# A change to a kernel

A Trainium2 kernel in raw Bass. Each change is traced through the code before it is run; then its result is given, and at the end why.

## The inputs

From the reference program:

~~~python
kernel_name = 'mk_decoder_postln_d2_seqx_r8_01f5c1'
~~~

The reference program's inputs, by name, type and shape:

~~~text
x: float32 [32, 128, 128]
ctx_1024: float32 [32, 128, 128]
L0_attn_Wq: float32 [24, 128]
L0_attn_Wk: float32 [24, 128]
L0_attn_Wv: float32 [128, 128]
L0_attn_Wo: float32 [128, 128]
L0_attn_scale: float32 []
L0_xattn_ln_gamma: float32 [128]
L0_xattn_ln_beta: float32 [128]
L0_xattn_w_q: float32 [128, 1024]
L0_xattn_w_kv: float32 [128, 2048]
L0_xattn_w_out: float32 [1024, 128]
L0_xattn_b_out: float32 [128]
L0_xattn_gate: float32 [1]
L0_ffn_router_w: float32 [128, 8]
L0_ffn_gate_proj: float32 [8, 128, 352]
L0_ffn_up_proj: float32 [8, 128, 352]
L0_ffn_down_proj: float32 [8, 352, 128]
L1_attn_W_in: float32 [400, 128]
L1_attn_conv_w: float32 [384, 4]
L1_attn_conv_b: float32 [384]
L1_attn_A_param: float32 [16]
L1_attn_dt_bias: float32 [16]
L1_attn_W_out: float32 [128, 128]
L1_xattn_Wq_c: float32 [128, 128]
L1_xattn_bq_c: float32 [128]
L1_xattn_Wk_s: float32 [128, 128]
L1_xattn_bk_s: float32 [128]
L1_xattn_Wv_s: float32 [128, 128]
L1_xattn_bv_s: float32 [128]
L1_xattn_Wq_s: float32 [128, 128]
L1_xattn_bq_s: float32 [128]
L1_xattn_Wk_c: float32 [128, 128]
L1_xattn_bk_c: float32 [128]
L1_xattn_Wv_c: float32 [128, 128]
L1_xattn_bv_c: float32 [128]
L1_xattn_Wg: float32 [128, 256]
L1_xattn_bg: float32 [128]
L1_ffn_Wr: float32 [128, 8]
L1_ffn_br: float32 [8]
L1_ffn_W1: float32 [8, 128, 512]
L1_ffn_b1: float32 [8, 512]
L1_ffn_W2: float32 [8, 512, 128]
L1_ffn_b2: float32 [8, 128]
~~~

## The kernel

This version passes the check below. Parts that the changes do not touch are left out, as marked.

~~~python
from contextlib import ExitStack
import numpy as np
import concourse.bass as bass
from concourse import mybir
F32 = mybir.dt.float32
F32R = mybir.dt.float32r
BF16 = mybir.dt.bfloat16
I32 = mybir.dt.int32
U32 = mybir.dt.uint32
ALU = mybir.AluOpType
ACT = mybir.ActivationFunctionType
AX = mybir.AxisListType
NB = 32
HB = 16
NT = 39
EPS = 1e-5
NEG = -1e38
WE = 1152
WF = 1030
# ... lines 20 to 63 left out
class Prog:
# ... lines 65 to 68 left out
    def add(self, eng, fn, wait, inc, step=1):
        waits = []
        for t in wait:
            if t is not None and self.seen.get((eng, t[0]), 0) < t[1]:
                self.seen[(eng, t[0])] = t[1]
                waits.append(t)
        if inc is not None:
            inc = (inc.split(".")[0] if step == 1 else inc) + "." + eng
        if inc is not None and inc not in self.sems:
            self.sems[inc] = self.ctx.enter_context(self.nc.semaphore(inc.replace(".", "_")))
            self.count[inc] = 0
        self.q[eng].append((waits, fn, inc, step))
        if inc is None:
            return None
        self.count[inc] += step
        return (inc, self.count[inc])
    def play(self, eng, e):
        for waits, fn, inc, step in self.q[eng]:
            for n, v in waits:
                e.wait_ge(self.sems[n], v)
# ... lines 89 to 95 stand in the diff
            return P.add("pe", lambda e: e.matmul(o, lhsT, rhs, start=start, stop=stop,
                                                  skip_group_check=True), wait, inc)
        def tp(o, i, wait=(), inc=None):
            return P.add("pe", lambda e: e.transpose(o, i, ident), wait, inc)
        def tt(o, x, y, op, wait=(), inc=None, eng="dve"):
            return P.add(eng, lambda e: e.tensor_tensor(o, x, y, op), wait, inc)
        def ts(o, x, s1, s2, op0, op1=None, wait=(), inc=None, eng="dve"):
            if op1 is None:
                return P.add(eng, lambda e: e.tensor_scalar(o, x, s1, None, op0), wait, inc)
            return P.add(eng, lambda e: e.tensor_scalar(o, x, s1, s2, op0, op1), wait, inc)
        def stt(o, x, s, y, op0, op1, wait=(), inc=None):
            return P.add("dve", lambda e: e.scalar_tensor_tensor(out=o, in0=x, scalar=s, in1=y, op0=op0, op1=op1),
                         wait, inc)
        def red(o, x, op, wait=(), inc=None, neg=False):
            return P.add("dve", lambda e: e.tensor_reduce(o, x, AX.X, op, negate=neg), wait, inc)
        def scan(o, x, y, wait=(), inc=None):
            return P.add("dve", lambda e: e.tensor_tensor_scan(o, x, y, 0.0, ALU.mult, ALU.add), wait, inc)
        def cp(o, x, wait=(), inc=None, eng="dve"):
            if eng == "act":
                return P.add("act", lambda e: e.activation(o, x, ACT.Copy), wait, inc)
            return P.add(eng, lambda e: e.tensor_copy(o, x), wait, inc)
        def rcp(o, x, wait=(), inc=None):
            return P.add("dve", lambda e: e.reciprocal(o, x), wait, inc)
        def act(o, x, f, wait=(), inc=None, bias=0.0, scale=1.0, accum=None):
            if accum is None:
                return P.add("act", lambda e: e.activation(o, x, f, bias=bias, scale=scale), wait, inc)
            return P.add("act", lambda e: e.activation(o, x, f, bias=bias, scale=scale, accum_out=accum), wait, inc)
        def fill(o, v, wait=(), inc=None, eng="dve"):
            return P.add(eng, lambda e: e.memset(o, v), wait, inc)
        def dma(o, x, wait=(), inc=None, eng="sp"):
            return P.add(eng, lambda e: e.dma_start(o, x), wait, inc, 16)
        top = [nc.sbuf_base + (-nc.sbuf_base) % 64]
        def at(name, cols, dt=F32, off=None):
            size = cols * (2 if dt == BF16 else 4)
            size += -size % 64
            if off is None:
                off = top[0]
                top[0] += size
            return nc.alloc_sbuf_tensor_at(name, [128, cols], dt, offset=off)
# ... lines 135 to 138 left out
        X = at("X", NB * 128)[:, :].rearrange("p (b c) -> p b c", b=NB)
        r0 = top[0]
# ... lines 141 to 150 left out
        r1 = region(8 * WE)
# ... lines 152 to 154 left out
        XR = [at(f"XR{i}", 512, F32R, off=r1 + 4096 + 2048 * i)[:, :].rearrange("p (k n) -> p k n", k=2) for i in range(2)]
        CR = [at(f"CR{i}", 512, F32R, off=r1 + 8192 + 2048 * i)[:, :].rearrange("p (k n) -> p k n", k=2) for i in range(2)]
        WCt = at("WCt", 8 * WE, off=r1)[:, :]
# ... lines 158 to 162 left out
        WFt = at("WFt", 8 * WF, off=r2)[:, :]
        r3 = region(2048 + 1024 + 1024)
        AL = at("AL", 2048, F32R, off=r3)[:, :].rearrange("p (h c) -> p h c", h=16)
        WVB = at("WVB", 1024, off=r3 + 8192)[:, :]
        WVL = at("WVL", 1024, F32R, off=r3 + 8192)[:, :]
        WOB = at("WOB", 1024, off=r3 + 12288)[:, :].rearrange("p (k c) -> p k c", k=8)
        r4 = region(256 * 3 + 256 + 2 * 1024 + 4 * 256)
        WQA = at("WQA", 256, off=r4)[:, :].rearrange("p (t c) -> p t c", t=2)
        WKA = at("WKA", 256, off=r4 + 1024)[:, :].rearrange("p (t c) -> p t c", t=2)
        WVA = at("WVA", 256, off=r4 + 2048)[:, :]
        AHI = at("AHI", 2048, F32R, off=r4 + 8192)[:, :].rearrange("p (h c) -> p h c", h=16)
        WOA = at("WOA", 256, off=r4 + 3072)[:, :].rearrange("p (t c) -> p t c", t=2)
        QA = [at(f"QA{i}", 1024, F32R, off=r2 + 16384 + 4096 * i)[:, :].rearrange("p (t n) -> p t n", t=2) for i in range(2)]
        VA = [at(f"VA{i}", 256, off=r2 + 24576 + 1024 * i)[:, :] for i in range(4)]
# ... lines 177 to 182 stand in the diff
        SM = at("SM", 24)[:, :].rearrange("p (k j) -> p k j", k=6)
        MX = at("MX", 24)[:, :].rearrange("p (k j) -> p k j", k=6)
        RS = at("RS", 24)[:, :].rearrange("p (k j) -> p k j", k=6)
        ST = [at(f"ST{i}", 8)[:, :] for i in range(12)]
        MV = [at(f"MV{i}", 4)[:, :] for i in range(12)]
        XH = [at(f"XH{i}", 128)[:, :] for i in range(4)]
        SW = at("SW", 16)[:, :]
        o_bt = top[0]
        BT = at("BT", 128)[:, :]
        BTZ = at("BTZ", 128)[:, :]
        RTE = at("RTE", 360)[:, :]
        PS = [ctx.enter_context(nc.psum_tensor(f"bank{i}", [128, 512], F32)) for i in range(8)]
        bank = [t[:, :] for t in PS]
        rel = {}
        def last(key):
            return rel.get(key, [])
        WQR = at("WQR", 128, off=r3 + 12288)[:, :]
        t_kon0 = dma(KON[0:128, 0:C_N0], a["kon"][:, 0:C_N0], inc="ld.kon0", eng="act")
        t_par = dma(PAR[:, 0:S_N], a["par"], inc="ld.par")
        t_wqr = dma(WQR[0:24, :], a["wqr"], inc="ld.wqr")
        t_wk = dma(WKA, a["wk"], inc="ld.wk")
        t_kon1 = dma(KON[:, C_N0:C_N1], a["kon"][:, C_N0:C_N1], inc="ld.kon1", eng="act")
        t_wv = dma(WVA, a["wv"], inc="ld.wv", eng="act")
        t_xt, t_x = [], []
        for c in range(8):
            t_xt.append(dma(XT[:, 512 * c:512 * c + 512], a["xT"][:, 512 * c:512 * c + 512], inc=f"ld.xt{c}"))
            if c == 0:
                t_wo = dma(WOA, a["wo"], inc="ld.wo")
                t_bo = dma(BT, a["bo"], inc="ld.bo")
            t_x.append(dma(X[:, 4 * c:4 * c + 4, :], a["x"][:, 4 * c:4 * c + 4, :], inc=f"ld.x{c}"))
# ... lines 213 to 216 left out
        t_mf = stt(MF[0:24, :], KON[0:24, C_E:C_E + 256], PAR[0:24, S_SCALE:S_SCALE + 1],
                   KON[0:24, C_DD:C_DD + 256], ALU.mult, ALU.add, wait=[t_par, t_kon0], inc="A.mf")
        t = mm(bank[7][:, 0:256], WQR[0:24, :], MF[0:24, :], wait=[t_mf, t_wqr], inc="A.wq")
        t_wq = cp(WQA, bank[7][:, 0:256].rearrange("p (t c) -> p t c", t=2), wait=[t], inc="A.wqc")
        rel["Y"] = [t_wq]
        t_mfr = t
        cp(identb, ident, wait=[t_kon1], inc="k.bf")
# ... lines 224 to 227 left out
        def ln_stats(z, wait):
            k = nln[0] % 12
            nln[0] += 1
            t = P.add("dve", lambda e: e.bn_stats(ST[k][:, 0:6], z), list(wait) + last(("ln", k)), "ln.st")
            t = P.add("dve", lambda e: e.bn_aggr(MV[k][:, 0:2], ST[k][:, 0:6]), [t], "ln.ag")
            t = ts(MV[k][:, 2:3], MV[k][:, 1:2], EPS, None, ALU.add, wait=[t], inc="ln.ep")
            t = tt(MV[k][:, 3:4], MV[k][:, 2:3], SW[:, 0:1], ALU.pow, wait=[t, t_sw], inc="ln.pw", eng="pool")
            return k, t
        def ln_apply(o, z, st, wait, inc):
            k, t = st
            t = ts(o, z, MV[k][:, 0:1], MV[k][:, 3:4], ALU.subtract, ALU.mult, wait=list(wait) + [t], inc=inc)
# ... lines 239 to 393 left out
        tB = {}
# ... lines 395 to 432 left out
        NU = 2 * NB
# ... lines 434 to 443 left out
        for i in range(NA):
# ... lines 445 to 465 left out
            if i - 1 in sched:
                fn, c, t = sched[i - 1]
                (A_k2 if fn is A_k else A_q2)(c, t)
            if i in sched:
                fn, c, t = sched[i]
# ... lines 471 to 563 left out
        POS = [at(f"POS{h}", 32, I32, off=r4 + 5120 + 128 * h)[:, :].rearrange("p (k b) -> p k b", k=2)
               for h in range(2)]
        WR = [at(f"WR{h}", 32, off=r4 + 5376 + 128 * h)[:, :].rearrange("p (k b) -> p k b", k=2) for h in range(2)]
        TE = [at(f"TE{h}", 40, I32, off=r4 + 5632 + 192 * h)[:, :] for h in range(2)]
# ... lines 568 to 570 left out
        XS = [at(f"XS{k}", 128, off=r4 + 11264 + 512 * k)[:, :] for k in range(4)]
        YS = [at(f"YS{k}", 128, off=r4 + 13312 + 512 * k)[:, :] for k in range(4)]
        XST = [at(f"XST{k}", 128, off=r4 + 15360 + 512 * k)[:, :] for k in range(2)]
        NTI = at("NTI", 8, I32)[:, :]
        xs = [nc.dram_tensor(f"xs{h}", [NT * 128, 128], F32, kind="Internal").ap() for h in range(2)]
        ys = [nc.dram_tensor(f"ys{h}", [NT * 128, 128], F32, kind="Internal").ap() for h in range(2)]
# ... lines 577 to 579 left out
        tC = {}
        def route(h):
# ... lines 582 to 592 left out
            g = tt(t1, s, wide(m1), ALU.subtract, wait=[g], inc=n)
# ... lines 594 to 598 left out
            for oh, m, v in ((oh1, mp, mv), (oh2, m2, mv2)):
                src = p if oh is oh1 else t1
                if oh is oh2:
                    g = stt(RW[3], RW[1], -2.0, RW[0], ALU.mult, ALU.add, wait=[g], inc=n)
# ... lines 603 to 605 left out
                g = tt(t2, src, wide(m), ALU.is_equal, wait=[g], inc=n)
                yield
                g = tt(t2, t2, e8, ALU.mult, wait=[g], inc=n)
# ... lines 609 to 611 left out
                g = tt(oh, t2, wide(v), ALU.is_equal, wait=[g], inc=n)
                yield
            g = tt(MB, RW[1], RW[2], ALU.add, wait=[g], inc=n)
# ... lines 615 to 620 left out
            g = cp(excl, bank[m][:, 0:128], wait=[g, k], inc=n)
            g = cp(eb(cnt), bank[m][:, 128:256].rearrange("p (b e) -> p e b", e=8), wait=[g], inc=n)
            rel[("M", m)] = [g]
            yield
            g = tt(den, mp, m2, ALU.add, wait=[g], inc=n)
            g = rcp(RV[:, 6, :], den, wait=[g], inc=n)
            yield
            g = tt(WR[h][:, 0, :], mp, RV[:, 6, :], ALU.mult, wait=[g], inc=n)
            g = tt(WR[h][:, 1, :], m2, RV[:, 6, :], ALU.mult, wait=[g], inc=n)
# ... lines 630 to 632 left out
            g = tt(off, incl, cnt, ALU.subtract, wait=[g], inc=n)
            yield
            nt, tend, tst = (RV[:, k, 0:8] for k in (7, 8, 9))
            g = ts(NTI, eb(incl)[:, :, HB - 1], 127.0, None, ALU.add, wait=[g], inc=n)
            yield
            g = ts(NTI, NTI, 7, None, ALU.logical_shift_right, wait=[g], inc=n)
            g = cp(nt, NTI, wait=[g], inc=n)
            yield
            g = scan(tend, KON[:, C_ONE:C_ONE + 8], nt, wait=[g], inc=n)
            g = tt(tst, tend, nt, ALU.subtract, wait=[g], inc=n)
            yield
            g = ts(tst, tst, 128.0, None, ALU.mult, wait=[g], inc=n)
            g = tt(eb(off), eb(off), tst.unsqueeze(2).broadcast_to((128, 8, HB)), ALU.add, wait=[g], inc=n)
            yield
            g = tt(v3(excl), v3(excl), off.rearrange("p (e b) -> p b e", b=HB), ALU.add, wait=[g], inc=n)
            yield
            for k, oh in enumerate((oh1, oh2)):
                g = tt(t1, oh, v3(excl), ALU.mult, wait=[g], inc=n)
                yield
                g = red(RV[:, 10, :], t1, ALU.add, wait=[g], inc=n)
                g = cp(POS[h][:, k, :], RV[:, 10, :], wait=[g], inc=n)
                yield
            tC["pos", h] = g
            te = RTE[0:1, 0:NT * 8].rearrange("p (j e) -> p j e", e=8)
            g = tt(te, KON[0:1, C_J:C_J + NT].unsqueeze(2).broadcast_to((1, NT, 8)),
                   tend[0:1, :].unsqueeze(1).broadcast_to((1, NT, 8)), ALU.is_ge, wait=[g], inc=n)
            yield
            g = red(RTE[0:1, 320:320 + NT], te, ALU.add, wait=[g], inc=n)
            yield
            g = ts(TE[h][0:1, 0:NT], RTE[0:1, 320:320 + NT], 7.0, None, ALU.min, wait=[g], inc=n)
            tC["te", h] = g
            rel["route"] = [g]
            yield
        def scatter(h):
            for b in range(HB * h, HB * h + HB):
                for k in range(2):
                    idx = POS[h][:, k, b - HB * h:b - HB * h + 1]
                    tC["sc", h] = P.add("pool", lambda e, idx=idx, b=b: e.indirect_dma_start(
# ... lines 671 to 684 stand in the diff
                B_S(i)
            if 1 <= i <= NU:
                B_norm(i - 1)
            if i < NU:
                if i % 8 == 0 and i // 8 + 1 < NB // 2:
                    todo = jobs(i // 8 + 1)
                if i % 8 == 4 and i // 8 + 2 < NB // 2:
                    B_parts(i // 8 + 2)
                if i == NU - 8:
                    t_wc.append(dma(WCt[:, 0:3072], a["we"][:, 0:3072],
                                    wait=[r for k in range(2) for n in ("XR", "CR") for r in last((n, k))], inc="ld.wc1"))
                n = 2 if i % 2 == 0 else 1
                for _ in range(n):
                    if todo:
                        todo.pop(0)()
            if 2 <= i < NU + 2:
                B_T(i - 2)
            if 3 <= i < NU + 3:
                B_AV(i - 3)
            for fn, lag in ((B_route, 11), (B_tp, 10), (B_ln, 8), (B_out, 7)):
                j = i - lag
                if j >= 0 and j % 4 == 0 and j // 4 < NB:
                    fn(j // 4)
# ... lines 708 to 796 stand in the diff
                idx = POS[h][:, n, b - HB * h:b - HB * h + 1]
                g = P.add("pool", lambda e, idx=idx, n=n: e.indirect_dma_start(
                    GA[k][:, n, :], None, ys[h], bass.IndirectOffsetOnAxis(ap=idx, axis=0)),
                    [tC["ys", h, q] for q in range(4)] + last(("GA", k)), f"C.ga{k}", 16)
            return g
        def combine(b, g):
            h, k = b // HB, b % 4
            g = stt(X[:, b, :], GA[k][:, 0, :], WR[h][:, 0, b % HB:b % HB + 1], X[:, b, :], ALU.mult, ALU.add,
                    wait=[g], inc="C.z")
            g = stt(X[:, b, :], GA[k][:, 1, :], WR[h][:, 1, b % HB:b % HB + 1], X[:, b, :], ALU.mult, ALU.add,
                    wait=[g], inc="C.z")
            rel[("GA", k)] = [g]
            return ln_stats(X[:, b, :], [g])
        bg = steps([lambda: route(1), lambda: scatter(1)])
        CU = at("CU", 2048, off=r0)[:, :].rearrange("p (h l) -> p h l", h=16)
        XP = at("XP", 3 * 132, off=r0 + 8192)[:, :].rearrange("p (k s) -> p k s", k=3)
        CO = at("CO", 384, off=r0 + 9792)[:, :].rearrange("p (k s) -> p k s", k=3)
        XTK = at("XTK", 128, off=r0 + 11328)[:, :]
        CUT = at("CUT", 16, off=r0 + 11840)[:, :]
        WDT = at("WDT", 1024, off=r0 + 12288)[:, :].rearrange("p (b c) -> p b c", b=8)
        CM = at("CM", 2048, off=r2 + 33024)[:, :].rearrange("p (h l) -> p h l", h=16)
        X3T = [at(f"X3T{k}", 128, off=r2 + 41216 + 512 * k)[:, :] for k in range(4)]
        WIN = at("WIN", 384, off=r2 + 43264)[:, :].rearrange("p (k c) -> p k c", k=3)
        WOD = at("WOD", 128, off=r2 + 44800)[:, :]
        EL = PP[0:3]
        Y0 = at("Y0", 128, off=r2 + 47360)[:, :]
        Y0T = at("Y0T", 128, off=r2 + 47872)[:, :]
        RN = [at(f"RN{g}", 128, off=o_ot + 6144 + 512 * g)[:, :] for g in range(4)]
        DW = [at(f"DW{k}", 128, off=o_bt if k == 3 else None)[:, :] for k in range(4)]
        DO = [at(f"DO{k}", 256, off=r3 + 14336 + 1024 * k)[:, :].rearrange("p (j s) -> p j s", j=2) for k in range(2)]
# ... lines 827 to 837 stand in the diff
        def D_tp(b):
            m = m_bank()
            g = tp(bank[m][:, 0:128], X[:, b, :], wait=[tC["x3", b]] + last(("M", m)), inc="D.xt")
            g = cp(X3T[b % 4], bank[m][:, 0:128], wait=[g, tB["av_pe"]] + last(("X3T", b % 4)), inc="D.xtc", eng="act")
            rel[("M", m)] = [g]
            tD["x3t", b] = g
        def D_dt(b):
            g = mm(bank[0][:, 0:128], WDT[:, b % 8, :], X3T[b % 4], start=(b % 8 == 0), stop=(b % 8 == 7),
                   wait=[tD["x3t", b], t_wdt] + (last("DT") if b % 8 == 0 else []), inc="D.dt")
            rel[("X3T", b % 4)] = [g]
            tD["dt", b] = g
        def D_conv():
            m = m_bank()
            for k in range(3):
                g = mm(bank[m][:, 128 * k:128 * k + 128], WIN[:, k, :], X3T[0],
                       wait=([tD["x3t", 0], t_win] + last(("M", m))) if k == 0 else (), inc="D.in" if k == 2 else None)
            rel[("X3T", 0)] = [g]
            g = cp(XP[:, :, 3:131], bank[m][:, 0:384].rearrange("p (k s) -> p k s", k=3), wait=[g, t_xp], inc="S")
            rel[("M", m)] = [g]
            tD["conv"] = g
        def ssd():
            g = tD["conv"]
            for k in range(3):
                w = S_CW + 4 * k
                g = ts(CO[:, k, :], XP[:, k, 0:128], PAR[:, w:w + 1], PAR[:, S_CB + k:S_CB + k + 1], ALU.mult, ALU.add,
                       wait=[g, t_xp], inc="S")
                for i in range(1, 4):
                    g = stt(CO[:, k, :], XP[:, k, i:i + 128], PAR[:, w + i:w + i + 1], CO[:, k, :], ALU.mult, ALU.add,
                            wait=[g], inc="S")
                if k == 0:
                    c = tt(CM, CO[:, 0, :].unsqueeze(1).broadcast_to((128, 16, 128)),
                           KON[:, C_HM:C_HM + 16].unsqueeze(2).broadcast_to((128, 16, 128)), ALU.mult,
                           wait=[g, tB["av_pe"]], inc="S", eng="pool")
# ... lines 871 to 873 left out
            k = tp(bank[m][:, 0:128], CO[:, 2, :], wait=[g] + last(("M", m)), inc="S")
            k = cp(XTK, bank[m][:, 0:128], wait=[k], inc="S")
# ... lines 876 to 880 left out
            u = tt(CU[0:16, :, :], DW[2][0:16, :].unsqueeze(1).broadcast_to((16, 16, 128)),
                   KON[0:16, C_I16:C_I16 + 16].unsqueeze(2).broadcast_to((16, 16, 128)), ALU.mult,
                   wait=[tD["cum", 0], t_kon, t_cu] + b_end, inc="S")
# ... lines 884 to 886 left out
            q = ts(CUT, bank[m][:, 0:16], -1.0, None, ALU.mult, wait=[q], inc="S")
# ... lines 888 to 891 left out
            for n in range(6):
                if 2 <= n:
                    hg = n - 2
                    m = m_bank()
                    for j in range(4):
                        h = 4 * hg + j
                        y = mm(bank[m][:, 8 * j:8 * j + 8], EL[hg % 3][:, j, :], XTK[:, 8 * h:8 * h + 8],
                               wait=([w[hg], k] + last(("M", m))) if j == 0 else (), inc="S")
                    rel[("PP", hg % 3)] = [y]
                    y = cp(Y0[:, 32 * hg:32 * hg + 32], bank[m][:, 0:32], wait=[y, tB["av_pe"]], inc="S")
                    rel[("M", m)] = [y]
                if 1 <= n < 5:
                    hg = n - 1
                    m = m_bank()
                    x = mm(bank[m], CO[:, 1, :], CM[:, 4 * hg:4 * hg + 4, :], wait=[c, g] + last(("M", m)), inc="S")
                    w[hg] = tt(EL[hg % 3], EL[hg % 3], bank[m].rearrange("p (j l) -> p j l", j=4), ALU.mult,
                               wait=[x, d[hg]], inc="S")
                    rel[("M", m)] = [w[hg]]
                if n < 4:
                    m = m_bank()
                    mm(bank[m], identb, masksb, start=True, stop=False, wait=[t_bf2] + last(("M", m)))
                    x = mm(bank[m], ones, CU[:, 4 * n:4 * n + 4, :], start=False, stop=True, wait=[u], inc="S")
# ... lines 914 to 925 left out
        def dgroup(g):
# ... lines 927 to 939 left out
            x = act(DW[0], DW[2], ACT.Exp, scale=-1.0, wait=[x], inc=n)
            yield
            rel["DW2"] = [x]
            x = scan(DW[3], ones, DW[0], wait=[x, tA["xb", NB - 1]], inc=n)
            yield
            x = tt(DW[1], DW[1], DW[3], ALU.mult, wait=[x, y], inc=n)
            x = rcp(RN[g], DW[1], wait=[x, tB["y_pe"]], inc=n)
# ... lines 947 to 949 left out
        def front(bs):
            st = {}
            n = len(bs)
            for i in range(n + 8):
# ... lines 954 to 962 left out
                if 7 <= i < n + 7:
# ... lines 964 to 968 left out
                    if b % 8 == 7:
                        tD["dtb", b // 8] = ts(RN[b // 8], bank[0][:, 0:128], PAR[:, S_DTB:S_DTB + 1], None, ALU.add,
                                               wait=[tD["dt", b], tB["y_pe"]], inc="D.n")
# ... lines 972 to 978 left out
        def D_expand(v):
            m = m_bank()
            for j in range(2):
                b = 2 * v + j
                g = mm(bank[m][:, 128 * j:128 * j + 128], SEL[:, b % 8, :], RN[b // 8],
                       wait=([tD["rn", b // 8]] + last(("M", m))) if j == 0 else (), inc="D.e" if j else None)
            g = tt(DO[v % 2], bank[m][:, 0:256].rearrange("p (j s) -> p j s", j=2),
                   Y0T.unsqueeze(1).broadcast_to((128, 2, 128)), ALU.mult,
                   wait=[g, tD["y0"], tB["y_pe"]] + last(("DO", v % 2)), inc="D.o")
            rel[("M", m)] = [g]
            tD["o", v] = g
        def D_out(v):
            m = m_bank()
            for j in range(2):
                g = mm(bank[m][:, 128 * j:128 * j + 128], DO[v % 2][:, j, :], WOD,
                       wait=([tD["o", v], t_wod] + last(("M", m))) if j == 0 else (), inc="D.y" if j else None)
            rel[("DO", v % 2)] = [g]
            x = X[:, 2 * v:2 * v + 2, :]
            g = tt(x, bank[m][:, 0:256].rearrange("p (j s) -> p j s", j=2), x, ALU.add,
                   wait=[g] + [tC["x3", 2 * v + j] for j in range(2)] + [tD["x3t", 2 * v + j] for j in range(2)],
                   inc="D.z")
            rel[("M", m)] = [g]
            for j in range(2):
                tD["ln", 2 * v + j] = ln_stats(X[:, 2 * v + j, :], [g])
        def D_ln(v):
            for b in (2 * v, 2 * v + 1):
                tD["x4", b] = ln_apply(X[:, b, :], X[:, b, :], tD["ln", b], [], "D.x4")
        def D_x4t(v):
            m = m_bank()
            for j in range(2):
                g = tp(bank[m][:, 128 * j:128 * j + 128], X[:, 2 * v + j, :],
                       wait=([tD["x4", 2 * v], tD["x4", 2 * v + 1]] + last(("M", m))) if j == 0 else (),
                       inc="D.x4t" if j else None)
            g = cp(XT[:, 256 * v:256 * v + 256], bank[m][:, 0:256],
                   wait=[g, tD["y0"], tD["rn", 3] if v >= 12 else None], inc="D.x4c", eng="act")
            rel[("M", m)] = [g]
            tD["x4t", v] = g
# ... lines 1016 to 1023 stand in the diff
                tD["wx"] = dma(WX, a["wx"], wait=[tC["te", 1]] + last("route"), inc="ld.wx", eng="act")
            elif i >= NT + 5:
                next(fr, None)
                from_queue()
                if ("y0" in tD and ("rn", 1) in tD) or D_next[0]:
                    for fn, n in ((D_x4t, 3), (D_out, 1), (D_ln, 2), (D_expand, 0)):
                        if 0 <= D_next[0] - n < NB // 4:
# ... lines 1031 to 1041 stand in the diff
        EC = [at(f"EC{k}", 512, off=r3 + 2048 * k)[:, :].rearrange("p (d n) -> p d n", d=2) for k in range(2)]
        EX = [at(f"EX{k}", 256, off=r3 + 4096 + 1024 * k)[:, :] for k in range(2)]
        ED = [at(f"ED{k}", 256, off=r3 + 6144 + 1024 * k)[:, :] for k in range(2)]
        EZ = [at(f"EZ{k}", 256, off=r3 + 8192 + 1024 * k)[:, :] for k in range(2)]
        HT = [at(f"HT{k}", 512, off=r3 + 10240 + 2048 * k)[:, :].rearrange("p (k n) -> p k n", k=4) for k in range(2)]
        X5T = [at(f"X5T{k}", 128, off=r1 + 30912 + 512 * k)[:, :] for k in range(8)]
        FZ = [at(f"FZ{k}", 128, off=r4 + 11264 + 512 * k)[:, :] for k in range(2)]
        FS = at("FS", 64, off=r4 + 12288)[:, :].rearrange("p (k e) -> p k e", k=8)
        FI = at("FI", 64, U32, off=r4 + 12544)[:, :].rearrange("p (k e) -> p k e", k=8)
        MS = at("MS", 16, off=r4 + 12800)[:, :]
# ... lines 1052 to 1057 stand in the diff
        def E_qk(v):
            x4 = XT[:, 256 * v:256 * v + 256]
            cx = CT[:, 256 * v:256 * v + 256]
            r = v % 3
            xw = [tD["x4t", v], tD["wx"]]
            m = m_bank()
            mm(bank[m][:, 0:256], WX[:, 0, :], x4, wait=xw + last(("M", m)))
            g = mm(bank[m][:, 256:512], WX[:, 3, :], cx, inc="E.q")
            g0 = ts(EQ[r][:, 0, :], bank[m][:, 0:256], par(S_BQC), SCL, ALU.add, ALU.mult,
                    wait=[g] + last(("EQ", r)) + c_end, inc="E.qc")
            tE["q", v] = ts(EQ[r][:, 1, :], bank[m][:, 256:512], par(S_BQS), SCL, ALU.add, ALU.mult, inc="E.qc")
# ... lines 1069 to 1075 left out
        def E_v(v):
# ... lines 1077 to 1084 left out
            tE["v", v] = cp(EV[r], bank[m].rearrange("p (j c) -> p j c", j=4), wait=[g] + last(("EV", r)) + c_end,
# ... lines 1086 to 1102 left out
        def E_T(v):
            g = sm_tp("E", v, bank[3], tE["n", v], last("ET"))
            g = cp(PT[v % 3], bank[3].rearrange("p (j s) -> p j s", j=4), wait=[g] + last(("PT", v % 3)), inc="E.pt",
# ... lines 1106 to 1121 left out
        def E_gate(v):
# ... lines 1123 to 1127 left out
            g = act(EX[v % 2], bank[m][:, 0:256], ACT.Tanh, bias=PAR[:, S_N + 1:S_N + 2], scale=0.5,
                    wait=[g, t_nbg] + last(("EX", v % 2)) + c_end, inc="E.ex")
            rel[("M", m)] = [g]
            tE["ex", v] = g
        def E_mix(v):
            g = stt(ED[v % 2], EX[v % 2], 1.0, ED[v % 2], ALU.add, ALU.mult, wait=[tE["ex", v], tE["d", v]], inc="E.m")
            rel[("EX", v % 2)] = [g]
            g = stt(ED[v % 2], ED[v % 2], 0.5, EC[v % 2][:, 1, :], ALU.mult, ALU.add, wait=[g], inc="E.m")
            rel[("EC", v % 2)] = [g, tE["g", v]]
            g = tt(EZ[v % 2], ED[v % 2], XT[:, 256 * v:256 * v + 256], ALU.add, wait=[g] + last(("EZ", v % 2)) + c_end,
# ... lines 1138 to 1140 left out
        def E_tp(v):
# ... lines 1142 to 1146 left out
            g = cp(X[:, 2 * v:2 * v + 2, :], bank[m][:, 0:256].rearrange("p (j s) -> p j s", j=2),
                   wait=[g, tD["x4t", v]], inc="E.zc", eng="act")
# ... lines 1149 to 1156 left out
        tF = {}
        def F_top(v):
            m = m_bank()
            for j in range(2):
                g = tp(bank[m][:, 128 * j:128 * j + 128], X[:, 2 * v + j, :],
                       wait=([tE["x5", v]] + last(("M", m))) if j == 0 else (), inc="F.xt" if j else None)
            tF["xt", v] = g
            for j in range(2):
                b = 2 * v + j
                g = act(X5T[b % 8], bank[m][:, 128 * j:128 * j + 128], ACT.Copy, accum=MS[:, b % 16:b % 16 + 1],
                        wait=[tF["xt", v]] + last(("X5T", b % 8)) + last(("MS", b % 16)) + c_end, inc="F.x")
                tF["x", b] = g
            rel[("M", m)] = [g]
        def F_score(v):
            m = m_bank()
            for j in range(2):
                b = 2 * v + j
                g = mm(bank[m][0:1, 8 * j:8 * j + 8], MS[:, b % 16:b % 16 + 1], PAR[:, S_WR1:S_WR1 + 8],
                       wait=[tF["x", b]] + (last(("M", m)) if j == 0 else []), inc="F.s")
                rel[("MS", b % 16)] = [g]
            for j in range(2):
                b = 2 * v + j
                k = b % 4
                s = FS[0:1, k, :]
                q = stt(s, bank[m][0:1, 8 * j:8 * j + 8], 1.0 / 128, PAR[0:1, S_BR:S_BR + 8], ALU.mult, ALU.add,
                        wait=[g] + c_end, inc="F.t")
                if j == 1:
                    rel[("M", m)] = [q]
                q = P.add("dve", lambda e, k=k: e.max(FS[0:1, 4 + k, :], FS[0:1, k, :]), [q], "F.t")
                q = P.add("dve", lambda e, k=k: e.max_index(FI[0:1, k, :], FS[0:1, 4 + k, :], FS[0:1, k, :]),
# ... lines 1187 to 1193 stand in the diff
            for f in range(4):
                g = mm(bank[7][:, 128 * f:128 * f + 128], w[:, 128 * f:128 * f + 128], X5T[b % 8],
                       wait=([tF["w", b], tF["x", b]] + last("FH")) if f == 0 else (), inc="F.h" if f == 3 else None)
            for f in range(4):
                q = act(HT[k][:, f, :], bank[7][:, 128 * f:128 * f + 128], ACT.Relu, bias=w[:, 1024 + f:1025 + f],
                        wait=([g] + last(("HT", k)) + c_end) if f == 0 else (), inc="F.r" if f == 3 else None)
            rel["FH"] = [q]
            tF["h", b] = q
        def F_out(b):
            w, k = WSF[b % 3], b % 2
            m = m_bank()
            for f in range(4):
                g = mm(bank[m][:, 0:128], w[:, 512 + 128 * f:640 + 128 * f], HT[k][:, f, :], start=(f == 0),
                       stop=(f == 3), wait=([tF["h", b]] + last(("M", m))) if f == 0 else (),
                       inc="F.o" if f == 3 else None)
            rel[("HT", k)] = [g]
            g = stt(FZ[k], bank[m][:, 0:128], w[:, 1028:1029], X5T[b % 8], ALU.add, ALU.add,
                    wait=[g] + last(("FZ", k)) + c_end, inc="F.z")
            rel[("M", m)] = [g]
            rel[("WSF", b % 3)] = [g]
            rel[("X5T", b % 8)] = [g]
            tF["z", b] = g
        def F_tp(b):
            m = m_bank()
            g = tp(bank[m][:, 0:128], FZ[b % 2], wait=[tF["z", b]] + last(("M", m)), inc="F.zt")
            rel[("FZ", b % 2)] = [g]
            g = cp(X[:, b, :], bank[m][:, 0:128], wait=[g, tF["xt", b // 2]], inc="F.zc", eng="act")
            rel[("M", m)] = [g]
            tF["zc", b] = g
        def F_st(b):
            tF["ln", b] = ln_stats(X[:, b, :], [tF["zc", b]])
        def F_ln(b):
            g = ln_apply(X[:, b, :], X[:, b, :], tF["ln", b], [], "F.y")
            tF["st"] = dma(out[b], X[:, b, :], wait=[g], inc="st")
# ... lines 1228 to 1257 left out
def finish(P, nc, dma, X, out, toks, done=None):
    if done is None:
        done = [dma(out.rearrange("b t c -> t b c"), X, wait=toks, inc="st")]
    P.add("sp", lambda e: e.nop(), done, None)
    with nc.Block() as blk:
        @blk.sync
        def _(e):
            P.play("sp", e)
        @blk.scalar
        def _(e):
            P.play("act", e)
        @blk.vector
        def _(e):
            P.play("dve", e)
        @blk.gpsimd
        def _(e):
            P.play("pool", e)
        @blk.tensor
        def _(e):
            P.play("pe", e)
def layouts(i):
# ... lines 1279 to 1308 left out
    win = i["L1_attn_W_in"]
    wdt = np.zeros((128, 8, 8, 16), f)
    for b in range(8):
        wdt[:, b, b, :] = win[384:400].T
    wf = np.zeros((128, 8, WF), f)
# ... lines 1314 to 1318 left out
    wx = np.stack([i["L1_xattn_" + n].T for n in ("Wq_c", "Wk_s", "Wv_s", "Wq_s", "Wk_c", "Wv_c")]
# ... lines 1320 to 1346 left out
~~~

## The check

Each version is built for the chip and then run in the instruction-level simulator with its race detector on. The run must end, and the outputs must be finite and agree with the reference within bounds. A version can fail by a data race, a semaphore race, a deadlock, NaN or inf, wrong values, a read of memory that it has not written, or a refusal by the build. The simulator fills memory that was never written with NaN and refuses most reads of bytes that still belong to an earlier tile.

## Change 1, to the kernel above

~~~diff
--- before.py
+++ after.py
@@ -89,7 +89,7 @@
             ins = fn(e)
             if inc is not None:
                 ins.then_inc(self.sems[inc], step)
-def build(nc, a, out, stop="F"):
+def build(nc, a, out):
     with ExitStack() as ctx:
         P = Prog(nc, ctx)
         def mm(o, lhsT, rhs, start=True, stop=True, wait=(), inc=None):
@@ -177,6 +177,7 @@
         PP = [at(f"PP{i}", 512)[:, :].rearrange("p (j s) -> p j s", j=4) for i in range(4)]
         PP += [at(f"PP{i}", 512, off=r2 + 28672 + 2048 * (i - 4))[:, :].rearrange("p (j s) -> p j s", j=4) for i in (4, 5)]
         depth = {"A": 6, "B": 4, "E": 4}
+        o_pt = top[0]
         PT = [at(f"PT{i}", 512)[:, :].rearrange("p (j s) -> p j s", j=4) for i in range(3)]
         o_ot = top[0]
         OT = [at(f"OT{i}", 1024)[:, :] for i in range(2)]
@@ -671,14 +672,101 @@
                         xs[h], bass.IndirectOffsetOnAxis(ap=idx, axis=0), X[:, b, :], None),
                         [tC["pos", h], tB["x2", b], t_xz[h]], f"C.sc{h}", 16)
                     yield
-        NU = 4 * NB
-        todo = []
         def steps(gens):
             for g in gens:
                 yield from g()
+        WS = [at(f"WS{k}", WE, off=o_pt if k == 3 else r3 + 4608 * k)[:, :] for k in range(4)]
+        HS = [at(f"HS{k}", 384, off=o_ot + 1536 * k)[:, :] for k in range(2)]
+        AC = [at(f"AC{k}", 384, off=o_ot + 3072 + 1536 * k)[:, :] for k in range(2)]
+        HS0 = [at(f"HSB{k}", 384, off=r0 + 1536 * k)[:, :] for k in range(2)]
+        AC0 = [at(f"ACB{k}", 384, off=r0 + 3072 + 1536 * k)[:, :] for k in range(2)]
+        def q_end():
+            return [r for k in range(2) for n in ("XR", "CR") for r in last((n, k))]
+        regs = {}
+        def staged(o, w, width, idx, wait, inc):
+            def fn(e):
+                if "r" not in regs:
+                    regs["r"] = e.alloc_register("expert")
+                e.reg_load(regs["r"], idx)
+                v = e.snap(regs["r"], min_val=0, max_val=7)
+                return e.tensor_copy(o, w[:, bass.ds(v * width, width)])
+            return P.add("dve", fn, wait, inc)
+        def C_load(t):
+            h, j, k = t // NT, t % NT, t % 4
+            tC["xs", t] = dma(XS[k], xs[h][128 * j:128 * j + 128, :],
+                                 wait=[tC["sc", h]] + q_end() + last(("XS", k)), inc=f"C.xs{k}")
+        def C_T(t):
+            bk = 1 + t % 2
+            g = tp(bank[bk][:, 384:512], XS[t % 4], wait=[tC["xs", t]] + last(("GU", bk)), inc="C.t")
+            rel[("XS", t % 4)] = [g]
+            g = cp(XST[t % 2], bank[bk][:, 384:512], wait=[g] + last(("XST", t % 2)), inc="C.tc", eng="act")
+            rel[("GU", bk)] = [g]
+            tC["xt", t] = g
+        def C_W(t):
+            h, j = t // NT, t % NT
+            tC["ws", t] = staged(WS[t % 4], WCt, WE, TE[h][0:1, j:j + 1],
+                                 [tC["te", h]] + t_wc + last(("WS", t % 4)) + q_end()
+                                 + ([tB["ot", NB - 1], tB["y_pe"]] if t >= 2 else []), "C.ws")
+        TS = NT + 18
+        def C_GU(t):
+            hs, ac = (HS0[t % 2], AC0[t % 2]) if t < 4 else (HS[t % 2], AC[t % 2])
+            for u in range(2):
+                bk = 1 + 2 * u + t % 2
+                for f in range(3):
+                    g = mm(bank[bk][:, 128 * f:128 * f + 128], WS[t % 4][:, 384 * u + 128 * f:384 * u + 128 * f + 128],
+                           XST[t % 2], wait=([tC["xt", t], tC["ws", t]] + last(("GU", bk))) if f == 0 else (),
+                           inc="C.gu" if f == 2 else None)
+                if u == 0:
+                    if t < TS:
+                        s = act(hs, bank[bk][:, 0:384], ACT.Silu, wait=[g] + last(("HS", t % 2)), inc="C.si")
+                    else:
+                        s = act(hs, bank[bk][:, 0:384], ACT.Tanh, scale=0.5, wait=[g] + last(("HS", t % 2)), inc="C.si")
+                        s = stt(hs, hs, 1.0, bank[bk][:, 0:384], ALU.add, ALU.mult, wait=[s], inc="C.si")
+                    rel[("GU", bk)] = [s]
+            rel[("XST", t % 2)] = [g]
+            g = tt(ac, hs, bank[3 + t % 2][:, 0:384], ALU.mult, wait=[s, g] + last(("AC", t % 2)),
+                   inc="C.ac")
+            rel[("GU", 3 + t % 2)] = [g]
+            rel[("HS", t % 2)] = [g]
+            tC["ac", t] = g
+        def C_D(t):
+            h, j = t // NT, t % NT
+            ac = AC0[t % 2] if t < 4 else AC[t % 2]
+            for f in range(3):
+                g = mm(bank[7][:, 0:128], ac[:, 128 * f:128 * f + 128],
+                       WS[t % 4][:, 768 + 128 * f:768 + 128 * f + 128], start=(f == 0), stop=(f == 2),
+                       wait=([tC["ac", t]] + last("CY")) if f == 0 else (), inc="C.d" if f == 2 else None)
+            rel[("WS", t % 4)] = [g]
+            rel[("AC", t % 2)] = [g]
+            tC["d_pe"] = g
+            k = t % 4
+            g = act(YS[k], bank[7][:, 0:128], ACT.Copy, wait=[g] + last(("YS", k)), inc="C.yc", scale=0.5 if t >= TS else 1.0)
+            rel["CY"] = [g]
+            tC["y_act"] = g
+            g = dma(ys[h][128 * j:128 * j + 128, :], YS[k], wait=[g], inc=f"C.ys{k}", eng="act")
+            rel[("YS", k)] = [g]
+            tC["ys", h, k] = g
+        def experts():
+            n = 2 * NT
+            for i in range(n + 5):
+                if i < n:
+                    C_load(i)
+                if i >= 5:
+                    C_D(i - 5)
+                if 1 <= i < n + 1:
+                    C_W(i - 1)
+                if 3 <= i < n + 3:
+                    C_GU(i - 3)
+                if 2 <= i < n + 2:
+                    C_T(i - 2)
+                yield i
+        NU = 4 * NB
+        todo = []
         t_wc = [dma(WCt[:, 3072:8 * WE], a["we"][:, 3072:8 * WE], wait=a_pe, inc="ld.wc0")]
+        ex = experts()
+        EB = 8
         bg = steps([lambda: route(0), lambda: scatter(0)])
-        for i in range(NU + 15):
+        for i in range(NU + EB):
             if i < 13:
                 A_tail(NA + i)
             if i < NU:
@@ -708,89 +796,17 @@
             if i > 4 * HB + 8:
                 next(bg, None)
                 next(bg, None)
+            if i == NU + 2:
+                rel["DT"] = last(("S", 0))
+                for k, key in ((1, ("S", 1)), (2, ("T", 0)), (3, ("T", 1)), (4, "O")):
+                    rel[("GU", k)] = last(key)
+            if i == NU + 4:
+                rel["CY"] = last("Y")
+            if NU <= i < NU + EB:
+                next(ex)
         for _ in bg:
             pass
-        if stop == "B":
-            finish(P, nc, dma, X, out, [tB["x2", b] for b in range(NB)])
-            return
-        WS = [at(f"WS{k}", WE, off=r3 + 4608 * k)[:, :] for k in range(3)]
-        HS = [at(f"HS{k}", 384, off=o_ot + 1536 * k)[:, :] for k in range(2)]
-        AC = [at(f"AC{k}", 384, off=o_ot + 3072 + 1536 * k)[:, :] for k in range(2)]
-        q_end = [r for k in range(2) for n in ("XR", "CR") for r in last((n, k))]
         b_end = [tB["r", NB - 1], tB["ot", NB - 1], tB["y_pe"]]
-        regs = {}
-        def staged(o, w, width, idx, wait, inc):
-            def fn(e):
-                if "r" not in regs:
-                    regs["r"] = e.alloc_register("expert")
-                e.reg_load(regs["r"], idx)
-                v = e.snap(regs["r"], min_val=0, max_val=7)
-                return e.tensor_copy(o, w[:, bass.ds(v * width, width)])
-            return P.add("dve", fn, wait, inc)
-        def C_load(t):
-            h, j, k = t // NT, t % NT, t % 4
-            tC["xs", t] = dma(XS[k], xs[h][128 * j:128 * j + 128, :],
-                                 wait=[tC["sc", h]] + q_end + last(("XS", k)), inc=f"C.xs{k}")
-        def C_T(t):
-            bk = 1 + t % 2
-            g = tp(bank[bk][:, 384:512], XS[t % 4], wait=[tC["xs", t]] + last(("GU", bk)), inc="C.t")
-            rel[("XS", t % 4)] = [g]
-            g = cp(XST[t % 2], bank[bk][:, 384:512], wait=[g] + last(("XST", t % 2)), inc="C.tc", eng="act")
-            rel[("GU", bk)] = [g]
-            tC["xt", t] = g
-        def C_W(t):
-            h, j = t // NT, t % NT
-            tC["ws", t] = staged(WS[t % 3], WCt, WE, TE[h][0:1, j:j + 1],
-                                 [tC["te", h]] + t_wc + last(("WS", t % 3)) + b_end, "C.ws")
-        def C_GU(t):
-            for u in range(2):
-                bk = 1 + 2 * u + t % 2
-                for f in range(3):
-                    g = mm(bank[bk][:, 128 * f:128 * f + 128], WS[t % 3][:, 384 * u + 128 * f:384 * u + 128 * f + 128],
-                           XST[t % 2], wait=([tC["xt", t], tC["ws", t]] + last(("GU", bk))) if f == 0 else (),
-                           inc="C.gu" if f == 2 else None)
-                if u == 0:
-                    s = act(HS[t % 2], bank[bk][:, 0:384], ACT.Silu, wait=[g] + last(("HS", t % 2)), inc="C.si")
-                    rel[("GU", bk)] = [s]
-            rel[("XST", t % 2)] = [g]
-            g = tt(AC[t % 2], HS[t % 2], bank[3 + t % 2][:, 0:384], ALU.mult, wait=[s, g] + last(("AC", t % 2)),
-                   inc="C.ac")
-            rel[("GU", 3 + t % 2)] = [g]
-            rel[("HS", t % 2)] = [g]
-            tC["ac", t] = g
-        def C_D(t):
-            h, j = t // NT, t % NT
-            for f in range(3):
-                g = mm(bank[7][:, 0:128], AC[t % 2][:, 128 * f:128 * f + 128],
-                       WS[t % 3][:, 768 + 128 * f:768 + 128 * f + 128], start=(f == 0), stop=(f == 2),
-                       wait=([tC["ac", t]] + last("CY")) if f == 0 else (), inc="C.d" if f == 2 else None)
-            rel[("WS", t % 3)] = [g]
-            rel[("AC", t % 2)] = [g]
-            tC["d_pe"] = g
-            k = t % 4
-            g = cp(YS[k], bank[7][:, 0:128], wait=[g] + last(("YS", k)), inc="C.yc", eng="act")
-            rel["CY"] = [g]
-            tC["y_act"] = g
-            g = dma(ys[h][128 * j:128 * j + 128, :], YS[k], wait=[g], inc=f"C.ys{k}", eng="act")
-            rel[("YS", k)] = [g]
-            tC["ys", h, k] = g
-        rel["DT"], rel["CY"] = last(("S", 0)), last("Y")
-        for k, key in ((1, ("S", 1)), (2, ("T", 0)), (3, ("T", 1)), (4, "O")):
-            rel[("GU", k)] = last(key)
-        def experts(beside):
-            n = 2 * NT
-            for i in range(n + 5):
-                if i < n:
-                    C_load(i)
-                if i >= 5:
-                    C_D(i - 5)
-                if 2 <= i < n + 2:
-                    C_W(i - 2)
-                if 3 <= i < n + 3:
-                    C_GU(i - 3)
-                if 2 <= i < n + 2:
-                    C_T(i - 2)
-                beside(i)
         def gather(b):
             h, k = b // HB, b % 4
             for n in range(2):
@@ -827,11 +843,6 @@
         WX = at("WX", 1024, off=r4)[:, :].rearrange("p (k c) -> p k c", k=8)
         SEL = KON[:, C_SEL:C_SEL + 1024].rearrange("p (b c) -> p b c", b=8)
         ones = KON[:, C_ONE:C_ONE + 128]
-        t_win = dma(WIN, a["win"], wait=b_end + [tB["av_pe"]], inc="ld.win", eng="act")
-        t_wdt = dma(WDT, a["wdt"], wait=b_end, inc="ld.wdt", eng="act")
-        t_wod = dma(WOD, a["wod"], wait=b_end + [tB["av_pe"]], inc="ld.wod", eng="act")
-        t_wf = dma(WFt, a["wf"], wait=b_end + [tB["av_pe"]], inc="ld.wf", eng="act")
-        t_cu = fill(CU, 0.0, wait=b_end, inc="D.xp", eng="pool")
         t_xp = fill(XP, 0.0, wait=b_end, inc="D.xp", eng="pool")
         tD = {}
         queue, squeue = [], []
@@ -1016,8 +1027,8 @@
         fr = front(range(HB))
         def beside(i):
             if i < NT - 1:
-                next(bg, None)
-                next(bg, None)
+                for _ in range(2 if i < 24 else 3):
+                    next(bg, None)
             elif i == NT - 1:
                 for _ in bg:
                     pass
@@ -1031,11 +1042,20 @@
                             fn(D_next[0] - n)
                     D_next[0] += 1
         D_next = [0]
-        experts(beside)
+        t_wf = []
+        for i in ex:
+            beside(i)
+            if i == 12:
+                t_win = dma(WIN, a["win"], wait=b_end + [tB["av_pe"]], inc="ld.win")
+                t_wdt = dma(WDT, a["wdt"], wait=b_end, inc="ld.wdt")
+                t_wod = dma(WOD, a["wod"], wait=b_end + [tB["av_pe"]], inc="ld.wod")
+            if 16 <= i < 24:
+                e = i - 16
+                t_wf.append(dma(WFt[:, WF * e:WF * e + WF], a["wf"][:, WF * e:WF * e + WF],
+                                wait=b_end + [tB["av_pe"]], inc="ld.wf"))
+            if i == 8:
+                t_cu = fill(CU, 0.0, wait=b_end + [tC["d_pe"]], inc="D.xp", eng="pool")
         assert D_next[0] >= NB // 4 + 3, D_next
-        if stop == "C":
-            finish(P, nc, dma, X, out, [tC["x3", b] for b in range(HB)] + [t_wod, t_wf, tD["wx"]])
-            return
         EQ = [at(f"EQ{k}", 1024, off=r1 + 4096 * k)[:, :].rearrange("p (k n) -> p k n", k=4) for k in range(3)]
         EV = [at(f"EV{k}", 512, off=r1 + 12288 + 2048 * k)[:, :].rearrange("p (j c) -> p j c", j=4) for k in range(3)]
         WSF = [at(f"WSF{k}", WF, off=r1 + 18432 + 4160 * k)[:, :] for k in range(3)]
@@ -1052,6 +1072,8 @@
         c_end = [tC["ac", 2 * NT - 1], tC["d_pe"], tC["y_act"]] + [tC["ys", 1, q] for q in range(4)]
         SCL = float(1.0 / np.sqrt(np.float32(128.0)))
         t_nbg = ts(PAR[:, S_N + 1:S_N + 2], PAR[:, S_BG:S_BG + 1], 0.5, None, ALU.mult, wait=[t_par], inc="E.nbg")
+        for k in range(3):
+            rel[("PT", k)] = [tC["d_pe"]]
         tE = {}
         def par(k):
             return PAR[:, k:k + 1]
@@ -1187,7 +1209,7 @@
                           [q], "F.t")
                 tF["i", b] = q
         def F_w(b):
-            tF["w", b] = staged(WSF[b % 3], WFt, WF, FI[0:1, b % 4, 0:1], [tF["i", b], t_wf] + last(("WSF", b % 3))
+            tF["w", b] = staged(WSF[b % 3], WFt, WF, FI[0:1, b % 4, 0:1], [tF["i", b], t_wf[-1]] + last(("WSF", b % 3))
                                 + c_end, "F.w")
         def F_h(b):
             w, k = WSF[b % 3], b % 2
~~~

### Trace

1. The hunks, in order.
 - `build` loses `stop`.
 - `o_pt` names the offset of `PT`.
 - The expert phase moves ahead of the B loop. `WS` gains a fourth slot at `o_pt`, `HS0`/`AC0` lie in r0 for `t < 4`, and a Tanh form with a 0.5 output scale serves `t >= TS`. `C_W` runs at `i - 1`, and `q_end` becomes a function.
 - The B loop runs `NU + 8` trips instead of `NU + 15`. It calls `next(ex)` in the last eight and sets `rel` for banks 0 to 4 at NU+2 and for bank 7 at NU+4.
 - The loads `win`, `wdt`, `wod` and `wf` move to sp inside the expert loop, `wf` in eight pieces. The `CU` fill moves to `i == 8`.
 - `beside` advances `bg` two or three times per trip.
 - `rel[("PT", k)]` becomes `d_pe`, and `F_w` waits `t_wf[-1]`.

2. Does the shorter B loop drop a stage? NU = 128, so the last trip is 135. `B_route` has lag 11 and its last j is 124, which gives trip 135. `B_tp` ends at 134, `B_ln` at 132, `B_out` at 131, `B_AV` at 130 and `B_T` at 129. `A_tail` ends at trip 12. All printed stages finish, and `b_end` is built after the loop, when `tB["r", 31]` exists.

3. Is `tC["sc", 0]` final when `C_load(0)` reads it at trip 128? `bg` starts at i = 73 with two steps per trip. By trip 128, whose steps precede `next(ex)`, it has had 112. `scatter(0)` yields 32 times. The printed route shows about thirty yields, with a few gaps left out. The sum is well under 112, so the token is the last scatter.

4. Are the tokens for `C_W` present? `C_W(t)` is traced at trip 129+t. `C_W(2)` at 131 reads `tB["ot", 31]` and `tB["y_pe"]`. `B_out(31)` is called earlier in the same trip, and its call precedes `next(ex)`. `t_wc` received its second member at trip 120, before 129. No missing key appears.

5. WS slots. `WS[0..2]` cover r3+0 to r3+13824, and `WS[3]` covers 4608 of the 6144 bytes of `PT`.
 - `C_W(0)` and `C_W(1)` write r3+0..9216, over `AL` and the first 1024 bytes of `WVB`/`WVL`. Their wait is `q_end()`, the last readers of `XR` and `CR`. The projection jobs run out before trip 128, and the Trainium skill's page TensorE: Matmul & The Clock Gate states that matmuls complete in program order. The exact last readers of `AL` and `WVL` are in lines left out.
 - `C_W(2)` reaches `WOB` at r3+12288. It waits `y_pe`, the projection that reads `WOB`.
 - `C_W(3)` writes over `PT`. The AV matmuls that read `PT` feed `ot`, which it waits for.

6. Slot reuse. In trip i the order is `C_D(i-5)`, `C_W(i-1)`, `C_GU(i-3)`, `C_T(i-2)`. `C_W(4)` at i = 5 reuses slot 0, and `C_D(0)` at i = 5 has just set `rel[("WS", 0)]`. Middle trip i = 40: `C_W(39)` takes slot 3 and `C_D(35)`, slot 3, comes first. At i = 78, `C_W(77)` takes slot 1 after `C_D(73)`. No wait points forward, so there is no cycle.

7. PSUM hand-over. `C_T(0)` at trip 130 uses bank 1, whose `rel` is set that trip from `("S", 1)`; `B_S` ended at 127. `C_GU(0)` uses banks 1 and 3, `C_GU(1)` at 132 banks 2 and 4. Could `last("O")` at trip 130 be too early if bank 4 is evacuated in `B_out` at 131? The projection behind `y_pe` must wait for `OT`, and it precedes `C_GU(1)` on the tensor queue, so that queue has already passed the evacuation. Bank 7: `C_D(0)` is at trip 133; `CY` is taken at 132, after `B_out(31)` and `B_ln(31)`.

8. Is r0 free for `HS0` and `AC0`? `E` writes `XT` after `tD["y0"]`, and `v >= 12` (byte 12288, where `WDT` starts) also waits `tD["rn", 3]`. So `XT` appears to lie at r0, and `HS0`/`AC0` cover its columns 0 to 1535, batches 0 to 11. Those were consumed by projections long before trip 131. The Silu write waits the gate matmul, which waits `ws`, which waits `q_end`. Whether some B scratch also lies there is in lines 141 to 150, left out.

9. `HS[0]` at `o_ot` is first written at t = 4, where `OT` was. Its gate matmul waits `ws` 4 on dve, and dve already waited `ot` and `y_pe` at `C_W(2)`. `AC` follows by the same chain. Switching from `HS0` to `HS` keeps the key `("HS", t % 2)`, which only adds waits.

10. `CU` covers r0+0..8192, over `HS0`/`AC0`. Its fill comes after ex trip 8, where `C_D(3)` set `d_pe`. That matmul reads `AC0[1]`, and it follows the multiply that read `HS0[1]`; t = 2 is earlier on the same queues. The t = 3 case is the last user, so the fill is ordered. `XP` at r0+8192 does not touch them. `t_cu` is used only by `ssd`, which needs `tD["conv"]`, after i = NT+5.

11. The Tanh form, first at t = 57. `hs = (tanh(x/2) + 1) * x` is twice silu(x); `C_D` then applies 0.5 for the same `t >= TS`, and the product is linear in between. The stt has one PSUM input, and `rel[("GU", bk)]` becomes that stt, which itself waited the Tanh. The writes into `hs` wait the previous multiply. Values and ordering hold.

12. `bg` for half 1. `for i in ex` starts at 8. Trips 8..23 give 32 steps, 24..37 give 42, and `beside(38)` drains the rest. `C_load(39)` runs at ex trip 39, after that drain, and `C_W(39)` at trip 40. Both tokens exist.

13. The moved loads. All wait `b_end` (and `av_pe` for r2), as before. `t_win`, `t_wdt` are bound at i = 12, their users start at 44 or later. The eight `wf` pieces share `ld.wf.sp`. Can an early value be mistaken? The only wait is `t_wf[-1]`, value 128, the whole sum of 8 × 16, so no subset of pieces can meet it. The slices `WF*e` tile 0..8240 exactly.

14. `PT` in E. `WS[3]` was last read by `C_D(75)`; `d_pe` is `C_D(77)`, later on the tensor queue. The copy into `PT` in `E_T` waits `last(("PT", ...))`, so the overlap closes.

15. `stop` in the left-out lines. Both printed uses at build level are removed, and `mm` has its own argument. Any unseen use or caller argument is not visible.

16. Weighing. No printed line yields a fault. The riskiest new access is the early write of `WS[0..1]` and `HS0` beside the end of B, closed by `q_end()` in `C_W` and by tensor queue order. What remains is what lines left out place in r0 and r3. The forecast is a pass.

Verdict before the run: it passes the check (chance of passing: 80 in 100).

### Result

The version passed the check.

## Why change 1 passed

A near version failed with a data race:

~~~text
RaceCondition: Single-core race (core 0)
READ(ACB1_185) without proper synchronization with prior op WRITE(CU_186) which is Pool instruction #395, but this READ is only synchronized with Pool instructions through #394.
Prior Instruction I-10747 :  PL Memset wait:S[C_pe]>=16 out=[dt.float32@CU_186_set:[[2048, 128], [1, 2048]]] mode=Const constant=0  update:S[D_pool]++1
Current Instruction I-16219 :  PE Matmult wait:S[C_act]>=12 out=[dt.float32@bank7_set:[[512, 128], [1, 128]]] in=[dt.float32@WS0_175_set+768:[[1152, 128], [1, 128]], dt.float32@ACB1_185_set:[[384, 128], [1, 128]]] start_tensor_calc=True stop_tensor_calc=False tile_size=(128, 128) tile_position=(0, 0) 
~~~

From that version to this one (the hunks that bear on the fault; 10 others are left out):

~~~diff
--- before.py
+++ after.py
@@ -838,9 +844,4 @@
         SEL = KON[:, C_SEL:C_SEL + 1024].rearrange("p (b c) -> p b c", b=8)
         ones = KON[:, C_ONE:C_ONE + 128]
-        t_win = dma(WIN, a["win"], wait=b_end + [tB["av_pe"]], inc="ld.win", eng="act")
-        t_wdt = dma(WDT, a["wdt"], wait=b_end, inc="ld.wdt", eng="act")
-        t_wod = dma(WOD, a["wod"], wait=b_end + [tB["av_pe"]], inc="ld.wod", eng="act")
-        t_wf = dma(WFt, a["wf"], wait=b_end + [tB["av_pe"]], inc="ld.wf", eng="act")
-        t_cu = fill(CU, 0.0, wait=b_end + [tC["d_pe"]], inc="D.xp", eng="pool")
         t_xp = fill(XP, 0.0, wait=b_end, inc="D.xp", eng="pool")
         tD = {}
@@ -1042,10 +1043,18 @@
                     D_next[0] += 1
         D_next = [0]
+        t_wf = []
         for i in ex:
             beside(i)
+            if i == 12:
+                t_win = dma(WIN, a["win"], wait=b_end + [tB["av_pe"]], inc="ld.win")
+                t_wdt = dma(WDT, a["wdt"], wait=b_end, inc="ld.wdt")
+                t_wod = dma(WOD, a["wod"], wait=b_end + [tB["av_pe"]], inc="ld.wod")
+            if 16 <= i < 24:
+                e = i - 16
+                t_wf.append(dma(WFt[:, WF * e:WF * e + WF], a["wf"][:, WF * e:WF * e + WF],
+                                wait=b_end + [tB["av_pe"]], inc="ld.wf"))
+            if i == 8:
+                t_cu = fill(CU, 0.0, wait=b_end + [tC["d_pe"]], inc="D.xp", eng="pool")
         assert D_next[0] >= NB // 4 + 3, D_next
-        if stop == "C":
-            finish(P, nc, dma, X, out, [tC["x3", b] for b in range(HB)] + [t_wod, t_wf, tD["wx"]])
-            return
         EQ = [at(f"EQ{k}", 1024, off=r1 + 4096 * k)[:, :].rearrange("p (k n) -> p k n", k=4) for k in range(3)]
         EV = [at(f"EV{k}", 512, off=r1 + 12288 + 2048 * k)[:, :].rearrange("p (j c) -> p j c", j=4) for k in range(3)]
~~~

The most fragile place is the fill of `CU`. `CU` covers r0+0 to r0+8192, and `HS0`/`AC0` use the first 6144 of those bytes for tiles 0 to 3. The version holds because `t_cu = fill(CU, 0.0, wait=b_end + [tC["d_pe"]], ...)` is traced under `if i == 8`. By then expert trip 8 has called `C_D(3)`, the last reader of `AC0[1]`, so `tC["d_pe"]` is that matmul's token. It also follows the multiply that read `HS0[1]`.

The near version had the same wait list but traced the fill before `for i in ex`, after only trips 0 to 7. `tC["d_pe"]` was then `C_D(2)`. Counting increments of `C_pe` gives 15 after trip 6, and `C_D(2)` makes 16, which is the Memset's `wait:S[C_pe]>=16`. The racing Matmult reads `ACB1` and `WS0` at offset 768 with `start_tensor_calc=True`. That is the first matmul of `C_D(3)` under the old `t % 3`. The rule comes from the code: a token in a wait list is the value held when the line is traced. The message confirms it.

The trace in hindsight. The forecast was right. Step 10 decided it: it names `C_D(3)`, `AC0[1]` and the fill after expert trip 8, though step 16 ranked another access as riskiest.

Step 3 is false in "about thirty yields": the printed yields run 19 times. With 32 for `scatter(0)` that is 51 plus unseen ones, against 112 steps.

Step 8 is false in "`E` writes `XT`": `D_x4t` writes it, and `E_qk` reads it. The place of `XT` at r0 was inferred.

Steps 5, 7, 8 and 15 leaned on lines left out: readers of `AL`, `WVL`, `WOB` and `PT`, the evacuation of bank 4, r0 scratch, callers using `stop`. The pass settles these for the simulator; the chip was not run.

To carry over. When a fill or load reuses scratch bytes of a software pipeline and waits on a "latest" token such as `tC["d_pe"]`, work out which tile that token names at the line's place in tracing order, and compare it with the last tile that uses the bytes.
